# A change to a kernel

A Trainium2 kernel in raw Bass. Each change is traced through the code before it is run; then its result is given, and at the end why.

## The inputs

From the reference program:

~~~python
kernel_name = 'mk_adaln_d1_jaxref_r4_9f3fa3'
~~~

The reference program's inputs, by name, type and shape:

~~~text
L0_attn_x: float32 [1, 4096, 256]
L0_attn_mem: float32 [64, 256]
L0_attn_wq: float32 [256, 256]
L0_attn_wk: float32 [256, 256]
L0_attn_wv: float32 [256, 256]
L0_attn_wo: float32 [256, 256]
L0_attn_w1: float32 [1024, 256]
L0_attn_b1: float32 [1024]
L0_attn_w2: float32 [256, 1024]
L0_attn_b2: float32 [256]
L0_attn_lin1: float32 [256, 256]
L0_attn_lin2: float32 [256, 256]
L0_attn_alpha: float32 []
L0_attn_theta: float32 []
L0_ffn_wg: float32 [64, 256]
L0_ffn_shared_w1: float32 [1536, 256]
L0_ffn_shared_w2: float32 [256, 768]
L0_ffn_expert_w1: float32 [64, 1536, 256]
L0_ffn_expert_w2: float32 [64, 256, 768]
L0_c: float32 [1, 256]
L0_wmod: float32 [256, 1536]
~~~

## The kernel

This version passes the check below. Parts that the changes do not touch are left out, as marked.

~~~python
import math
from contextlib import ExitStack
import concourse.bass as bass
from concourse import mybir
F32 = mybir.dt.float32
F32R = mybir.dt.float32r
BF16 = mybir.dt.bfloat16
I32 = mybir.dt.int32
U32 = mybir.dt.uint32
ALU = mybir.AluOpType
ACT = mybir.ActivationFunctionType
AX = mybir.AxisListType.X
P = 128
D = 256
DC = D // P
HID = 1024
HC = HID // P
# ... lines 18 to 20 left out
TOKENS = 4096
TILES = TOKENS // P
CH = 512
TPC = CH // P
CHUNKS = TOKENS // CH
# ... lines 26 to 28 left out
FFN = 768
FC = FFN // P
CAP = 160
CAP_B = CAP - P
HALF = CAP // 2
ROW = D + E + 1
# ... lines 35 to 39 left out
def wait_past(engine, sem, value):
    if isinstance(value, int) and value <= 0:
        return
    engine.wait_ge(sem, value)
# ... lines 44 to 46 left out
def flat(a):
    names = "abcd"[:len(a.shape) - 1]
    return a.rearrange(f"p {' '.join(names)} -> p ({' '.join(names)})")
def mm_split(nc, out, w, x, first, last):
    pairs = ((w[0], x[0]), (w[0], x[1]), (w[1], x[0]))
    for i, (a, b) in enumerate(pairs):
        ins = nc.tensor.matmul(out, a, b, start=first and i == 0, stop=last and i == 2, skip_group_check=True)
    return ins
# ... lines 55 to 66 left out
def inverse_sqrt(dve, done, calls, y, var, t):
# ... lines 68 to 76 left out
    for k, op in enumerate(ops):
        op().then_inc(done, 1)
        dve.wait_ge(done, calls * RSQRT_OPS + k + 1)
def shared_buffers(nc, ctx, inner):
    def sb(where, name, shape, dt=F32):
        return where.enter_context(nc.sbuf_tensor(name, shape, dt))
    return {
        "mod": sb(ctx, "mod", [P, 6, D]),
        "ident": sb(ctx, "ident", [P, P]),
        "early": sb(ctx, "early", [P, HC * CH]),
        "last_row": sb(ctx, "last_row", [P, TPC, ROW]),
        "last_index": sb(ctx, "last_index", [P, TPC, TOPK], U32),
        "w1T": [sb(inner, f"w1T_{part}", [P, DC, HID], F32R) for part in ("high", "low")],
        "w2T": [sb(inner, f"w2T_{part}", [P, HC, D], F32R) for part in ("high", "low")],
        "b1c": sb(inner, "b1c", [P, HC]),
        "b2c": sb(inner, "b2c", [P, DC]),
        "pair": [sb(inner, f"pair_{part}", [P, HC, P], F32R) for part in ("high", "low")],
# ... lines 94 to 96 left out
def cut(pair, *at):
    return tuple(t[at] for t in pair)
def memory_stage(nc, T, buf, psum, S):
    with ExitStack() as ctx:
        def sb(name, shape, dt=F32):
            return ctx.enter_context(nc.sbuf_tensor("a_" + name, shape, dt))
        def split(name, shape):
            return sb(name + "_high", shape, F32R), sb(name + "_low", shape, F32R)
        w1T, w2T, mod, ident, b1c, b2c = (buf[k] for k in ("w1T", "w2T", "mod", "ident", "b1c", "b2c"))
        wqk = sb("wqk", [P, 2, DC, D])
        wv = split("wv", [P, DC, D])
        woT = sb("woT", [P, DC, D])
        w2n = split("w2n", [P, DC, HID])
# ... lines 110 to 132 left out
        xms = [split(f"xm{q}", [P, D]) for q in range(4)]
        xT = sb("xT", [P, DC, P])
        xTs = split("xT", [P, DC, P])
        qT = split("qT", [P, DC, P])
        kT = split("kT", [P, DC, 2, P])
# ... lines 138 to 149 left out
        h = flat(buf["last_row"][:])[:, 0:HID]
        e_sum = flat(buf["last_row"][:])[:, HID:HID + D]
        gp = sb("gp", [P, HID])
        hT = buf["pair"]
        e = sb("e", [P, D])
        es = [split(f"e{p}", [P, D]) for p in range(2)]
        eT = split("eT", [P, DC, P])
        with ExitStack() as at_first:
            raw = [at_first.enter_context(nc.sbuf_tensor(f"a_raw{i}", [P, HID], F32))[:] for i in range(8)]
        dzs = [split(f"dz{p}", [P, HID]) for p in range(2)]
        hsp = [split(f"h{p}", [P, HID]) for p in range(2)]
        dz_raw, h_raw, w2T_raw = raw[2:4], raw[6:8], raw[4:6]
        wmod = [a.rearrange("p (k n) -> p k n", k=DC) for a in raw[0:3]]
# ... lines 163 to 165 left out
        x_pre = [a.rearrange("p (t d) -> p t d", t=TPC)
                 for a in (dz_raw[1], h_raw[0], h_raw[1], dz_sum[:], raw[1], dz_raw[1], dz_raw[0], dz_raw[1])]
        def bank(b, n=CH):
            return psum[b][:, 0:n]
# ... lines 170 to 172 left out
        def mm(out, lhsT, rhs, first, last):
            return nc.tensor.matmul(out, lhsT, rhs, start=first, stop=last, skip_group_check=True)
# ... lines 175 to 190 left out
        def _(sp):
# ... lines 192 to 201 left out
            sp.dma_start(wmod[0], T["wmod"][:, :, 0:CH]).then_inc(S("wmod_in0"), 16)
# ... lines 203 to 208 left out
            for j in (1, 2):
                sp.dma_start(wmod[j], T["wmod"][:, :, j * CH:(j + 1) * CH]).then_inc(S(f"wmod_in{j}"), 16)
# ... lines 211 to 231 left out
            def clear_slots(i):
                part = bass.ds(i * CLEARED, CLEARED)
                for half, rows in enumerate((P, CAP_B)):
# ... lines 235 to 248 left out
            for half, rows in enumerate((P, CAP_B)):
# ... lines 250 to 262 left out
            sp.dma_start(first_xT(buf).rearrange("p (t d) -> p t d", t=TPC),
                         T["xT"][0:CH, :].rearrange("(t p) d -> p t d", p=P)).then_inc(S("xT_first"), 16)
# ... lines 265 to 270 left out
        def _(pool):
# ... lines 272 to 306 left out
            def weight_low(i, name, raw, pair):
                pool.wait_ge(S("w_high"), i)
                pool.tensor_tensor(flat(pair[1][:]), flat(raw[:]), flat(pair[0][:]).bitcast(F32), ALU.subtract)\
# ... lines 310 to 351 left out
        def _(act):
            act.wait_ge(S("cond_in"), 16)
            act.activation(cond_s[:], cond[:], ACT.Sigmoid).then_inc(S("cond_s"), 1)
            def weight_high(name, raw, high):
                act.wait_ge(S(name), 16)
                act.copy(high, raw).then_inc(S("w_high"), 1)
            def turned(n):
# ... lines 359 to 361 left out
                act.copy(flat(xT[:]), bank(6, D)).then_inc(S("xT"), 1)
                wait_past(act, S("z_mm"), 2 * n)
                act.copy(flat(xTs[0][:]), bank(6, D)).then_inc(S("xT_high"), 1)
# ... lines 365 to 369 left out
            def error_high(m, pm):
                act.wait_ge(S("e"), m + 1)
                wait_past(act, S("dW_mm"), 4 * m - 4 - 4 * pm)
                act.copy(es[pm][0][:], e[:]).then_inc(S("e_high"), 1)
                act.wait_ge(S("eT_mm"), m + 1)
                wait_past(act, S("dh_mm"), 2 * m)
                act.copy(flat(eT[0][:]), bank(2, D)).then_inc(S("eT_high"), 1)
                wait_past(act, S("swaT_out"), (m - 1) * 16)
                act.copy(flat(swaT[:]), psum[2][:, D:2 * D]).then_inc(S("swaT"), 1)
            def dz_high(m, pm):
# ... lines 380 to 386 left out
                elif not known(m, 2):
                    act.wait_ge(S("stats"), CHUNKS)
                for g in range(2):
                    act.wait_ge(S("dz"), 2 * m + g + 1)
                    act.copy(dzs[pm][0][:, g * CH:(g + 1) * CH], dz[:, g * CH:(g + 1) * CH])\
# ... lines 392 to 394 left out
            def body(n, q, pairs):
# ... lines 396 to 400 left out
                act.copy(flat(qT[0][:]), bank(0, D))
                act.copy(kT[0][:, :, p, :], psum[0][:, D:2 * D].rearrange("p (c t) -> p c t", c=DC))\
# ... lines 403 to 407 left out
                if known(n, 1):
                    act.wait_ge(S("v_mm"), n + 1)
                    wait_past(act, S("o_mm"), n)
                    act.copy(v[:, p, :], bank(1, D)).then_inc(S("v"), 1)
# ... lines 412 to 414 left out
                act.copy(xms[q][0][:], xm[:]).then_inc(S("xm_high"), 1)
# ... lines 416 to 424 left out
                if not known(n, 1):
                    act.wait_ge(S("v_mm"), n + 1)
                    act.copy(v[:, p, :], bank(1, D)).then_inc(S("v"), 1)
# ... lines 428 to 440 left out
                act.copy(flat(probT[:, 2:4, :, :]), bank(2)).then_inc(S("probT_hi"), 1)
                for g in range(2):
                    act.wait_ge(S("hT_mm"), 2 * n + g + 1)
                    wait_past(act, S("pred_mm"), n)
                    act.copy(flat(hT[0][:, 4 * g:4 * g + 4, :]), bank(3 + g)).then_inc(S("hT_high"), 1)
# ... lines 446 to 453 left out
                elif not known(n, 2):
                    act.wait_ge(S("stats"), 3)
                act.copy(hsp[p][0][:], h[:]).then_inc(S("h_high"), 1)
# ... lines 457 to 461 left out
                elif not known(n, 2):
# ... lines 463 to 467 left out
                act.copy(swa[:], psum[7][:, D:2 * D]).then_inc(S("swa"), 1)
# ... lines 469 to 475 left out
            act.copy(flat(hT[0][:]), first_xT(buf)).then_inc(S("xT_first_high"), 1)
            dz_high(LAST, 0)
            for j in range(4):
                act.wait_ge(S("dW"), 4 * (LAST - 1) + j + 1)
                k, part = j // 2, slice((j % 2) * CH, (j % 2 + 1) * CH)
                act.copy(w1T[0][:, k, part], dW1T[:, k, part]).then_inc(S("w_high"), 1)
            for g in range(4):
                act.wait_ge(S("w2T_mm"), g + 1)
                act.copy(flat(w2T[0][:, 2 * g:2 * g + 2, :]), bank(W2T_AT[g])).then_inc(S("w_high"), 1)
            act.wait_ge(S("w_high"), 14)
        @block.vector
        def _(dve):
            def weight_low(i, raw, pair):
                dve.wait_ge(S("w_high"), i)
                dve.tensor_tensor(pair[1], raw, pair[0].bitcast(F32), ALU.subtract).then_inc(S("w_low"), 1)
# ... lines 491 to 509 left out
            def deviations(call, chunks):
                cols = slice(chunks[0] * TPC, (chunks[-1] + 1) * TPC)
                dve.wait_ge(S("moments"), chunks[-1] + 1)
                inverse_sqrt(dve, S("rstd"), call, rstd[:, cols], moments[:, cols, 1], half[:, cols])
                dve.scalar_tensor_tensor(out=offset[:, cols], in0=moments[:, cols, 0], scalar=-1.0, in1=rstd[:, cols],
# ... lines 515 to 537 left out
            def grad_z(m):
# ... lines 539 to 542 left out
                for g in range(2):
                    dve.wait_ge(S("dh_mm"), 2 * m + g + 1)
                    dve.tensor_tensor(dz[:, g * CH:(g + 1) * CH], bank((7, 0)[g]), gp[:, g * CH:(g + 1) * CH],
                                      ALU.mult).then_inc(S("dz"), 1)
            def grad_z_low(m, pm):
                for g in range(2):
                    dve.wait_ge(S("dz_high"), 2 * m + g + 1)
                    c = slice(g * CH, (g + 1) * CH)
                    dve.tensor_tensor(dzs[pm][1][:, c], dz[:, c], dzs[pm][0][:, c].bitcast(F32), ALU.subtract)\
                       .then_inc(S("dz_low"), 1)
            def gather_dW(b, into, banks, js=range(4)):
                for j in js:
                    part = into[:, j // 2, (j % 2) * CH:(j % 2 + 1) * CH]
                    dve.wait_ge(S("dW_mm"), 4 * b + j + 1)
                    wait_past(dve, S("dW"), 4 * b + j - 7)
                    dve.tensor_tensor(part, part, bank(banks[j]), ALU.add).then_inc(S("dW"), 1)
# ... lines 559 to 561 left out
            def body(n, q, pairs):
# ... lines 563 to 590 left out
                for g in range(2):
# ... lines 592 to 594 left out
                    dve.tensor_tensor(zb[:, g * CH:(g + 1) * CH], bank(5 + g), b1row[:, g * CH:(g + 1) * CH], ALU.add)\
# ... lines 596 to 598 left out
                elif known(n, 2) and not known(n, 3):
# ... lines 600 to 627 left out
                for g in range(2):
                    if first:
                        weight_low(4 + g, w2T_raw[g], (halves(w2T[0])[g], halves(w2T[1])[g]))
                    dve.wait_ge(S("hT_high"), 2 * n + g + 1)
                    wait_past(dve, S("pred_mm"), n)
                    dve.tensor_tensor(flat(hT[1][:, 4 * g:4 * g + 4, :]), bank(3 + g),
                                      flat(hT[0][:, 4 * g:4 * g + 4, :]).bitcast(F32), ALU.subtract)\
                       .then_inc(S("hT_low"), 1)
# ... lines 636 to 649 left out
                elif not known(n, 2):
                    statistics(5)
                elif known(n, 3) and not known(n, 4):
                    deviations(1, range(1, CHUNKS))
# ... lines 654 to 675 left out
            dve.tensor_tensor(flat(hT[1][:]), first_xT(buf), flat(hT[0][:]).bitcast(F32), ALU.subtract)\
# ... lines 677 to 679 left out
            def w1_low(j):
                k, part = j // 2, slice((j % 2) * CH, (j % 2 + 1) * CH)
# ... lines 682 to 689 left out
            for b, at in ((b1c, slice(0, HC)), (b2c, slice(HC, HC + DC))):
                dve.scalar_tensor_tensor(out=b[:], in0=b[:], scalar=keep[:, 0:1], in1=psum[3][:, at],
# ... lines 692 to 695 left out
        def _(pe):
            pe.wait_ge(S("ident"), 1)
            def modulations(js):
                pe.wait_ge(S("cond_w"), 1)
                for j in js:
                    pe.wait_ge(S(f"wmod_in{j}"), 16)
                    for k in range(DC):
                        ins = mm(bank(MOD_BANK[j]), cond_w[:, k, :], wmod[j][:, k, :], k == 0, k == DC - 1)
# ... lines 704 to 720 left out
            def backward(m):
# ... lines 722 to 724 left out
                for g in range(2):
                    for k in range(DC):
                        ins = mm_split(nc, bank((7, 0)[g]), cut(eT, slice(None), k, slice(None)),
                                       cut(w2n, slice(None), k, slice(g * CH, (g + 1) * CH)), k == 0, k == DC - 1)
                    ins.then_inc(S("dh_mm"), 1)
            def gradient_w2(b, tiles, banks):
                pe.wait_ge(S("e_low"), b + len(tiles))
                pe.wait_ge(S("h_low"), b + len(tiles))
                for j in range(4):
                    yield j
                    for t in tiles:
                        ins = mm_split(nc, bank(banks[j]),
                                       cut(es[t], slice(None), slice((j // 2) * P, (j // 2 + 1) * P)),
                                       cut(hsp[t], slice(None), slice((j % 2) * CH, (j % 2 + 1) * CH)),
                                       t == tiles[0], t == tiles[-1])
                    ins.then_inc(S("dW_mm"), 1)
            def gradient_w1(b, tiles, banks):
                pe.wait_ge(S("xm_low"), b - 1 + len(tiles))
                pe.wait_ge(S("dz_low"), 2 * (b - 1 + len(tiles)))
                for j in range(4):
                    yield j
                    for t, at in enumerate(tiles):
                        ins = mm_split(nc, bank(banks[j]),
                                       cut(xms[at], slice(None), slice((j // 2) * P, (j // 2 + 1) * P)),
                                       cut(dzs[t], slice(None), slice((j % 2) * CH, (j % 2 + 1) * CH)),
                                       t == 0, at == tiles[-1])
                    ins.then_inc(S("dW_mm"), 1)
            def gradient(n, q):
# ... lines 753 to 756 left out
                for j in part:
                    if j == 0:
                        pe.wait_ge(S("v"), n + 1)
                    elif j == 1:
# ... lines 761 to 763 left out
            def values(n):
# ... lines 765 to 768 left out
                for k in range(DC):
                    ins = mm_split(nc, bank(1, D), cut(xTs, slice(None), k, slice(None)),
                                   cut(wv, slice(None), k, slice(None)), k == 0, k == DC - 1)
                ins.then_inc(S("v_mm"), 1)
            def hidden_layer(n, g, ks):
                for k in ks:
                    ins = mm_split(nc, bank(5 + g), cut(xTs, slice(None), k, slice(None)),
                                   cut(w1T, slice(None), k, slice(g * CH, (g + 1) * CH)), k == 0, k == DC - 1)
                if ks[-1] == DC - 1:
                    ins.then_inc(S("z_mm"), 1)
            def body(n, q, pairs):
# ... lines 780 to 784 left out
                for j in range(4):
                    for k in range(DC):
                        ins = mm(psum[0][:, j * P:(j + 1) * P], wqk[:, j // 2, k, (j % 2) * P:(j % 2 + 1) * P],
# ... lines 788 to 798 left out
                for c in range(DC):
                    for i, (left, right) in enumerate(((0, 0), (0, 1), (1, 0))):
                        for b in range(2):
                            rows = slice(b * DH, (b + 1) * DH)
                            ins = mm(psum[3 + b][:, c * D:(c + 1) * D], qT[left][rows, c, :], kT[right][rows, c, :, :],
# ... lines 804 to 845 left out
                for c in range(DC):
                    for t in range(2):
                        for b in range(2):
                            hd = 2 * c + b
                            ins = mm(psum[5][b * DH:(b + 1) * DH, c * P:(c + 1) * P],
# ... lines 851 to 855 left out
                for k in range(HC):
                    if k % 4 == 0:
                        pe.wait_ge(S("hT_low"), 2 * n + k // 4 + 1)
                        if first:
                            pe.wait_ge(S("w_low"), 4 + k // 4)
                    ins = mm_split(nc, bank(7, D), cut(hT, slice(None), k, slice(None)),
                                   cut(w2T, slice(None), k, slice(None)), k == 0, k == HC - 1)
# ... lines 863 to 866 left out
                for k in range(DC):
                    ins = mm(psum[7][:, D:2 * D], oT[:, k, :], woT[:, k, :], k == 0, k == DC - 1)
# ... lines 869 to 871 left out
            def last_w1(at, t, first, last):
                for j in range(4):
                    ins = mm_split(nc, bank(3 + j),
                                   cut(xms[at], slice(None), slice((j // 2) * P, (j // 2 + 1) * P)),
                                   cut(dzs[t], slice(None), slice((j % 2) * CH, (j % 2 + 1) * CH)), first, last)
# ... lines 877 to 904 left out
            for g in range(4):
                for j in (2 * g, 2 * g + 1):
                    ins = mm_split(nc, psum[W2T_AT[g]][:, (j % 2) * D:(j % 2 + 1) * D],
                                   cut(hsp[0], slice(None), slice(j * P, (j + 1) * P)),
                                   cut(es[0], slice(None), slice(None)), False, j % 2 == 1)
# ... lines 910 to 913 left out
            for j in range(HC):
                mm(psum[3][:, j:j + 1], dz_sum[:, j * P:(j + 1) * P], ones[:, 0:1], True, True)
            for j in range(DC):
                ins = mm(psum[3][:, HC + j:HC + j + 1], e_sum[:, j * P:(j + 1) * P], ones[:, 0:1], True, True)
            ins.then_inc(S("db_mm"), 1)
def token_stage(nc, T, buf, psum, S):
    with ExitStack() as ctx:
        def sb(name, shape, dt=F32):
            return ctx.enter_context(nc.sbuf_tensor("b_" + name, shape, dt))
        def split(name, shape):
            return sb(name + "_high", shape, F32R), sb(name + "_low", shape, F32R)
# ... lines 925 to 932 stand in the diff
        token = sb("token", [P, TPC], I32)
        carry = sb("carry", [P, E])
        xT = sb("xT", [P, TPC, D])
        xTs = [t[:].rearrange("p j n -> p (j n)").rearrange("p (t d) -> p t d", t=TPC) for t in buf["pair"]]
        swaT = sb("swaT", [P, TPC, D])
        hidden = buf["early"][:].rearrange("p (j n) -> p j n", j=HC)
        h2 = split("h2", [P, HC, CH])
        om = sb("om", [P, TPC, D])
        g1 = sb("g1", [P, TPC, D])
        g2 = sb("g2", [P, TPC, D])
        x = sb("x", [P, TPC, D])
        x2 = sb("x2", [P, TPC, D])
        stats = sb("stats", [P, TPC, 6])
        moments = sb("moments", [P, TPC, 2])
        rstd = sb("rstd", [P, TPC])
# ... lines 948 to 954 stand in the diff
        gsum = sb("gsum", [P, TPC])
        grec = sb("grec", [P, TPC])
        top = sb("top", [P, TPC, TOPK])
        rest = sb("rest", [P, TPC, E])
        chosen = sb("chosen", [P, TPC, E])
        chosen_b = sb("chosen_b", [P, TPC, E], BF16)
        wsum = sb("wsum", [P, TPC])
# ... lines 962 to 967 left out
        row = sb("row", [P, TPC, ROW])
        def bank(b, n=CH):
            return psum[b][:, 0:n]
        def mm(out, lhsT, rhs, first, last):
            return nc.tensor.matmul(out, lhsT, rhs, start=first, stop=last, skip_group_check=True)
        def wide(a, n):
            return a.unsqueeze(2).to_broadcast([P, TPC, n])
        def rows_of(a):
            return a.unsqueeze(1).to_broadcast([P, TPC, D])
        def block_of(a, k):
# ... lines 978 to 992 stand in the diff
        swaT_tiles = T["swaT"].rearrange("(c t p) d -> p (c t) d", p=P, t=TPC)
        out_rows = T["out"][0:TOKENS, :].rearrange("(c t p) d -> p (c t) d", p=P, t=TPC)
        BANK_Z = range(8)
        BANK_FIRST = [3, 4, 5, 6] + W2T_AT
        BANK_SH = [2, 3, 4, 5, 6, 7, 0, 1, 2, 3, 4, 5]
        BANK_END = [2, 3, 4, 5, 0, 1, 6, 7, 2, 3, 4, 5]
        LIST = 16 * TPC * TOPK
        block = ctx.enter_context(nc.Block())
        @block.sync
        def _(sp):
# ... lines 1003 to 1006 left out
                sp.dma_start(xT[:], xT_tiles[:, tiles(c), :]).then_inc(S("xT_in"), 16)
            def load_swaT(c):
                wait_past(sp, S("parts"), c)
                sp.dma_start(swaT[:], swaT_tiles[:, tiles(c), :]).then_inc(S("swaT_in"), 16)
            def load(c):
                wait_past(sp, S("x2"), c)
                sp.dma_start(x[:], x_rows[:, tiles(c), :]).then_inc(S("x_in"), 16)
# ... lines 1014 to 1028 stand in the diff
            with sp.Fori(1, CHUNKS - 2) as c:
                load_xT(c + 2)
                load_swaT(c + 1)
                store(c)
                load(c + 1)
            load_swaT(CHUNKS - 1)
# ... lines 1035 to 1041 stand in the diff
            sp.wait_ge(S("level0"), 16 * TPC)
            sp.dma_start(first_rows(buf), slot_rows(T, 0)).then_inc(S("x_first"), 16)
            sp.wait_ge(S("base_out"), 16 * (CHUNKS - 1))
            sp.wait_ge(S("w1_first"), 16)
            sp.wait_ge(S("x_first"), 16)
        @block.gpsimd
        def _(pool):
            pool.memset(before[:], 1.0)
# ... lines 1050 to 1056 left out
            pool.iota(token[:], pattern=[[P, TPC]], base=0, channel_multiplier=1).then_inc(S("route_const"), 1)
            def tokens(c, row):
                if not isinstance(c, int) or c > 1:
                    wait_apart(pool, S("row_out"), (c - 1) * LIST, S("passed_pool"))
                pool.tensor_copy(row[:, :, D + E:ROW].bitcast(I32), token[:].unsqueeze(2)).then_inc(S("row_id"), 1)
                wait_apart(pool, S("row_id"), c, S("passed_pool"))
                pool.tensor_scalar(token[:], token[:], float(CH), None, ALU.add).then_inc(S("token"), 1)
                wait_apart(pool, S("token"), c, S("passed_pool"))
            def scatter(c, row, index, ks, done):
                wait_apart(pool, S("weight"), c, S("passed_pool"))
                wait_apart(pool, S("row_x"), c, S("passed_pool"))
# ... lines 1068 to 1074 stand in the diff
                tokens(c, row)
                scatter(c, row, index, range(TOPK), lambda k: S("row_out"))
            tokens(CHUNKS, buf["last_row"])
            scatter(CHUNKS, buf["last_row"], buf["last_index"], range(HELD), lambda k: S(f"level{k}"))
            pool.wait_ge(S("row_out"), (CHUNKS - 1) * LIST)
            for k in range(HELD):
                pool.wait_ge(S(f"level{k}"), 16 * TPC)
        @block.scalar
        def _(act):
            def late(c):
                for g in range(2):
# ... lines 1086 to 1109 stand in the diff
                act.copy(xTs[0][:], xT[:]).then_inc(S("xT_high"), 1)
            def body(c, after, more):
# ... lines 1112 to 1118 stand in the diff
                        act.wait_ge(S("h2"), c * HC + j)
                        wait_past(act, S("om_mm"), 2 * c)
# ... lines 1121 to 1130 stand in the diff
                    copy_rows(c, hm, row)
                for g, (dst, banks) in enumerate(((g1, (5, 6)), (g2, (7, 0)))):
                    for m in range(DC):
                        act.wait_ge(S("lin_mm"), c * 4 + 2 * g + m + 1)
                        wait_past(act, S("mT_mm"), 2 * c)
                        if g == 1:
                            wait_past(act, S("base_out"), (c - 1) * 16)
                        act.activation(block_of(dst, m), by_tile(bank(banks[m])), ACT.Sigmoid)\
                           .then_inc(S("gated"), 1)
# ... lines 1140 to 1148 stand in the diff
            body(CHUNKS - 1, True, False)
            late(CHUNKS)
            act.copy(buf["last_row"][:, :, 0:D], hm_last[:]).then_inc(S("row_x"), 1)
            late_shared(CHUNKS, BANK_END)
        @block.vector
        def _(dve):
            def clamps():
                dve.tensor_scalar(mod[:, 4, :], mod[:, 4, :], 1.0, None, ALU.add)
                clamp = hm
                for j, g in enumerate((2, 5)):
# ... lines 1159 to 1168 left out
            dve.wait_ge(S("route_const"), 1)
            def low(out, raw, high):
                return dve.tensor_tensor(out, raw, high.bitcast(F32), ALU.subtract)
            def x_low(c):
                dve.wait_ge(S("xT_high"), c)
                low(xTs[1][:], xT[:], xTs[0][:]).then_inc(S("xT_low"), 1)
            def h2_low(c):
                for g in range(4):
                    dve.wait_ge(S("h2_high"), c * HC + 2 * g + 2)
                    part = slice(2 * g, 2 * g + 2)
                    low(flat(h2[1][:, part, :]), flat(hidden[:, part, :]), flat(h2[0][:, part, :]))\
                        .then_inc(S("h2_low"), 1)
            def route(c, row):
                lp = bank(2, TPC * E).rearrange("p (t e) -> p t e", t=TPC)
                dve.wait_ge(S("gate_mm"), c)
# ... lines 1184 to 1191 stand in the diff
                dve.reciprocal(grec[:], gsum[:]).then_inc(S("grec"), 1)
                dve.wait_ge(S("grec"), c)
                dve.tensor_tensor(gate[:], gate[:], wide(grec[:], E), ALU.mult).then_inc(S("gate"), 1)
                wait_apart(dve, S("gate"), c, S("passed_dve"))
                for t in range(TPC):
                    ins = dve.max(top[:, t, :], gate[:, t, :])
                ins.then_inc(S("top"), 1)
                wait_apart(dve, S("top"), c, S("passed_dve"))
# ... lines 1200 to 1210 left out
                if row is not buf["last_row"]:
                    wait_past(dve, S("row_out"), (c - 1) * LIST)
                dve.tensor_tensor(row[:, :, D:D + E], gate[:], wide(wrec[:], E), ALU.mult).then_inc(S("weight"), 1)
# ... lines 1214 to 1233 left out
                if index is not buf["last_index"]:
                    wait_past(dve, S("row_out"), (c - 1) * LIST)
                dve.tensor_scalar(index[:], slot8[:], -1.0, float(E * CAP), ALU.mult, ALU.add).then_inc(S("index"), 1)
            def merge(c):
                dve.wait_ge(S("gated"), 4 * c + 2)
                dve.tensor_tensor(g1[:], g1[:], swaT[:], ALU.mult)
                dve.wait_ge(S("gated"), 4 * c + 4)
# ... lines 1241 to 1249 stand in the diff
                    dve.wait_ge(S("sh_mm"), (c - 1) * 2 * FC + 2 * j + 2)
# ... lines 1251 to 1259 stand in the diff
                    dve.wait_ge(S("so_mm"), 2 * c - 1 + g)
                    if not isinstance(c, int) or c < CHUNKS:
                        wait_past(dve, S("base_out"), (c - 1) * 16)
                    dve.tensor_tensor(base[:, 2 * g:2 * g + 2, :], bank(6 + g).rearrange("p (t d) -> p t d", t=2),
                                      mod[:, 5, :].unsqueeze(1).to_broadcast([P, 2, D]), ALU.mult)\
                       .then_inc(S("base_raw"), 1)
                    dve.wait_ge(S("base_raw"), 2 * c - 1 + g)
# ... lines 1267 to 1300 left out
            def body(c, after, more):
                h2_low(c)
                if after:
                    route(c, row)
                for m in range(DC):
                    dve.wait_ge(S("om_mm"), 2 * c + m + 1)
                    wait_past(dve, S("parts"), c)
                    dve.tensor_scalar(block_of(om, m), by_tile(bank(3 + m)), b2c[:, m:m + 1], None, ALU.add)\
                       .then_inc(S("om"), 1)
                if after:
# ... lines 1311 to 1324 stand in the diff
                    if after:
                        base_rows(c, c + 1, x2)
                    residual(c, x2, hm, False)
                else:
                    residual(c, x2_last, hm_last, True)
                    shared(c, BANK_SH)
            for g in range(4):
                low(flat(w2T[1][:, 2 * g:2 * g + 2, :]), bank(W2T_AT[g]), flat(w2T[0][:, 2 * g:2 * g + 2, :]))\
# ... lines 1333 to 1336 left out
            with dve.Fori(2, CHUNKS - 1) as c:
                body(c, True, True)
            body(CHUNKS - 1, True, False)
            route(CHUNKS, buf["last_row"])
            base_rows(CHUNKS - 1, CHUNKS, x2)
            slots_of(CHUNKS, buf["last_index"])
            shared(CHUNKS, BANK_END)
            base_rows(CHUNKS, CHUNKS, x2_last, last_base(buf))
        @block.tensor
        def _(pe):
# ... lines 1347 to 1355 left out
            def gates(c):
                pe.wait_ge(S("hT"), 2 * c)
                for t in range(TPC):
                    for k in range(DC):
                        ins = mm(psum[2][:, t * E:(t + 1) * E], hT[:, k, t * P:(t + 1) * P], wgT[:, k, :],
                                 k == 0, k == DC - 1)
                ins.then_inc(S("gate_mm"), 1)
            def ranks(c):
                pe.wait_ge(S("chosen"), c)
                flat = chosen_b[:].rearrange("p t e -> p (t e)")
                mm(psum[1][:, 0:TPC * E], every[:], flat, True, True)
                mm(psum[1][:, D:D + TPC * E], before[:], flat, True, True).then_inc(S("rank_mm"), 1)
            def shared_up(c, banks, step):
                for i in range(2 * FC):
                    j, part = i // 2, i % 2
                    step(i)
                    if i >= 8:
# ... lines 1373 to 1394 stand in the diff
                if i == 1:
                    pe.wait_ge(S("om"), 2 * c + 2)
                if i in (3, 4, 5, 6):
                    pe.wait_ge(S("gated"), 4 * c + i - 2)
                if i == 7:
                    pe.wait_ge(S("carry"), c * TPC)
            def after_merge(c, i):
# ... lines 1402 to 1411 left out
            def gate_of_attention(c, m):
                for k in range(DC):
                    ins = mm(bank(5 + m), linT[:, 0, k, m * P:(m + 1) * P], block_of(swaT, k), k == 0, k == DC - 1)
                ins.then_inc(S("lin_mm"), 1)
            def body(c, after, last=False):
                if after:
                    pe.wait_ge(S("xT_low"), c)
                for j in range(HC):
                    if not after and j >= 4:
# ... lines 1421 to 1423 left out
                    if j == 6 and after:
                        wait_past(pe, S("base_raw"), 2 * c - 2)
                    for k in range(DC):
                        ins = mm_split(nc, bank((BANK_Z if after else BANK_FIRST)[j]), cut(w1T, slice(None), k, slice(j * P, (j + 1) * P)),
                                       [block_of(a, k) for a in xTs], k == 0, k == DC - 1)
                    ins.then_inc(S("z_mm"), 1)
                if not after:
                    pe.wait_ge(S("lin_in"), 16)
                pe.wait_ge(S("swaT_in"), 16 * (c + 1))
                pe.wait_ge(S("h2"), c * HC + 6)
                gate_of_attention(c, 0)
                if after:
                    turn_rows(c, hm)
                pe.wait_ge(S("h2"), c * HC + 7)
                gate_of_attention(c, 1)
                if after:
                    gates(c)
                pe.wait_ge(S("h2"), c * HC + 5)
                for m in range(DC):
                    for k in range(HC):
                        if m == 0 and k % 2 == 0:
                            pe.wait_ge(S("h2_low"), c * 4 + k // 2 + 1)
                        ins = mm_split(nc, bank(3 + m), cut(w2T, slice(None), k, slice(m * P, (m + 1) * P)),
                                       cut(h2, slice(None), k, slice(None)), k == 0, k == HC - 1)
                    ins.then_inc(S("om_mm"), 1)
                if after:
                    ranks(c)
                for k in range(DC):
                    pe.wait_ge(S("om"), 2 * c + k + 1)
                    for m in range(DC):
                        ins = mm(bank((7, 0)[m]), linT[:, 1, k, m * P:(m + 1) * P], block_of(om, k), k == 0, k == DC - 1)
                        if k == DC - 1:
# ... lines 1456 to 1462 stand in the diff
                for g in range(2):
                    for b in range(4):
                        t, k = 2 * g + b // 2, b % 2
                        ins = turn(psum[2 + g][:, b * P:(b + 1) * P], g1[:, t, k * P:(k + 1) * P])
                    ins.then_inc(S("mT_mm"), 1)
                if last:
# ... lines 1469 to 1476 stand in the diff
            body(CHUNKS - 1, True, last=True)
            pe.wait_ge(S("gT"), (CHUNKS - 2) * FC + 4)
# ... lines 1479 to 1488 stand in the diff
    return buf["early"][:, DC * 2 * FFN:DC * 2 * FFN + TPC * D].rearrange("p (t d) -> p t d", t=TPC)
def slot_rows(T, n):
    return T["slots"][bass.ds(n * CAP, CAP), :].rearrange("(h p) d -> p h d", h=2)
def scatter_rows(pool, T, row, index, ks, last_slot, done):
    for k in ks:
        for t in range(TPC):
            pool.indirect_dma_start(
                out=T["slots"], out_offset=bass.IndirectOffsetOnAxis(ap=index[:, t, k:k + 1], axis=0),
                in_=row[:, t, :], in_offset=None, bounds_check=last_slot, oob_is_err=False).then_inc(done(k), 16)
def expert_stage(nc, T, buf, psum, S):
    with ExitStack() as ctx:
        def sb(name, shape, dt=F32):
            return ctx.enter_context(nc.sbuf_tensor("c_" + name, shape, dt))
        mod, ident = buf["mod"], buf["ident"]
        w1 = [buf["early"][:, 0:DC * 2 * FFN].rearrange("p (k f) -> p k f", k=DC), sb("w1_1", [P, DC, 2 * FFN])]
        w2 = [sb(f"w2_{p}", [P, FC, D]) for p in range(2)]
        x = [first_rows(buf)] + [sb(f"x{q}", [HALF, 2, ROW])[:] for q in range(1, 4)]
        xT = [sb(f"xT{p}", [P, DC, CAP]) for p in range(2)]
        sil = sb("sil", [P, FC, CAP])
        gT = [sb(f"gT{p}", [P, FC, CAP]) for p in range(2)]
        yT = sb("yT", [P, DC, CAP])
        y = sb("y", [HALF, 2, D])
        H = FC // 2
        Y_BANK = (5, 7)
        def mm(out, lhsT, rhs, first, last):
            return nc.tensor.matmul(out, lhsT, rhs, start=first, stop=last, skip_group_check=True)
# ... lines 1515 to 1548 left out
        def _(act):
            def y_cols(n):
                for m in range(DC):
                    act.wait_ge(S("y_mm"), n + 1)
                    wait_past(act, S("yR_mm"), n)
                    ins = act.copy(yT[:, m, :], psum[Y_BANK[m]][:, 0:CAP])
                ins.then_inc(S("yT"), 1)
            def step(n, q, rows_in, weights_in):
# ... lines 1557 to 1559 left out
                act.copy(flat(xT[p][:]), psum[0][:, 0:DC * CAP]).then_inc(S("xT"), 1)
                if not isinstance(n, int) or n >= 1:
                    y_cols(n - 1)
                for g in range(2):
                    act.wait_ge(S("h_mm"), 4 * n + 2 * g + 1)
                    wait_past(act, S("gT"), 2 * n - 1 + g)
                    act.activation(flat(sil[:, g * H:(g + 1) * H, :]), psum[1 + 2 * g][:, 0:H * CAP], ACT.Silu)\
                       .then_inc(S("sil"), 1)
# ... lines 1568 to 1570 left out
        def _(dve):
# ... lines 1572 to 1579 left out
            def step(n, q, rows_in, weights_in):
                p = q % 2
                for g in range(2):
                    dve.wait_ge(S("sil"), 2 * n + g + 1)
                    dve.wait_ge(S("h_mm"), 4 * n + 2 * g + 2)
                    wait_past(dve, S("y_mm"), n - 1)
                    dve.tensor_tensor(flat(gT[p][:, g * H:(g + 1) * H, :]), psum[2 + 2 * g][:, 0:H * CAP],
                                      flat(sil[:, g * H:(g + 1) * H, :]), ALU.mult).then_inc(S("gT"), 1)
# ... lines 1588 to 1592 left out
        def _(pool):
            last_row = pool.to_reg(TOKENS + CAP - 1)
            def step(n, q, rows_in, weights_in):
                wait_past(pool, S("added"), n * 32)
                wait_apart(pool, S("y"), n + 1, S("passed_pool"))
                for h in range(2):
                    token = x[q][:, h, D + E:ROW].bitcast(U32)
                    pool.indirect_dma_start(
                        out=T["out"], out_offset=bass.IndirectOffsetOnAxis(ap=token, axis=0),
                        in_=y[:, h, :], in_offset=None, bounds_check=last_row, oob_is_err=True,
                        compute_op=ALU.add).then_inc(S("added"), 16)
            last_slot = pool.to_reg(E * CAP - 1)
            scatter_rows(pool, T, buf["last_row"], buf["last_index"], range(HELD, TOPK), last_slot,
# ... lines 1606 to 1610 left out
        def _(pe):
# ... lines 1612 to 1619 left out
            def up(n, p, weights_in):
                wait_past(pe, S(f"w1_in{p}"), (weights_in - (1 - p)) * 16)
                pe.wait_ge(S("xT"), n + 1)
                for g in range(2):
                    for part in range(2):
                        wait_past(pe, S("sil" if part == 0 else "gT"), 2 * n - 1 + g)
                        for j in range(H):
                            col = ((FC if part == 0 else 0) + g * H + j) * P
                            for k in range(DC):
                                ins = mm(psum[1 + 2 * g + part][:, j * CAP:(j + 1) * CAP], w1[p][:, k, col:col + P],
                                         xT[p][:, k, :], k == 0, k == DC - 1)
                        ins.then_inc(S("h_mm"), 1)
            def down(n, p, weights_in):
                pe.wait_ge(S(f"w2_in{p}"), weights_in * 16)
                wait_past(pe, S("yT"), n)
                for g in range(2):
                    pe.wait_ge(S("gT"), 2 * n + g + 1)
                    for m in range(DC):
                        for k in range(g * H, (g + 1) * H):
                            ins = mm(psum[Y_BANK[m]][:, 0:CAP], w2[p][:, k, m * P:(m + 1) * P], gT[p][:, k, :],
                                     k == 0, k == FC - 1)
# ... lines 1641 to 1661 left out
def build(nc, T):
# ... lines 1663 to 1666 left out
    with ExitStack() as ctx:
        psum = [ctx.enter_context(nc.psum_tensor(f"bank{b}", [P, CH], F32)) for b in range(8)]
# ... lines 1669 to 1673 left out
def kernel(**inputs):
# ... lines 1675 to 1678 left out
    def split(w):
        k, n = w.shape
        return np.ascontiguousarray(w.reshape(k // P, P, n).transpose(1, 0, 2))
    w = {k[len("L0_"):]: v for k, v in a.items()}
    e1, e2 = w["ffn_expert_w1"], w["ffn_expert_w2"]
    arrays = {
        "x": w["attn_x"].reshape(TOKENS, D),
        "mem": w["attn_mem"],
        "wqkT": np.ascontiguousarray(np.stack([split(w["attn_wq"].T), split(w["attn_wk"].T)], axis=1)),
        "wvT": split(w["attn_wv"].T),
        "woT": split(w["attn_wo"].T),
        "w1T": split(w["attn_w1"].T),
        "w2T": split(w["attn_w2"].T),
        "w2n": split(w["attn_w2"]),
# ... lines 1693 to 1698 left out
        "linT": np.ascontiguousarray(np.stack([split(w["attn_lin1"].T), split(w["attn_lin2"].T)], axis=1)),
        "wgT": split(w["ffn_wg"].T),
        "s1T": split(w["ffn_shared_w1"].T),
        "s2T": split(w["ffn_shared_w2"].T),
        "e1T": np.ascontiguousarray(e1.reshape(E, 2 * FFN, DC, P).transpose(0, 3, 2, 1)),
        "e2T": np.ascontiguousarray(e2.reshape(E, D, FC, P).transpose(0, 3, 2, 1)),
        "c": np.ascontiguousarray(w["c"].reshape(DC, P).T),
        "wmod": split(w["wmod"]),
    }
    nc = bacc.Bacc("TRN2", target_bir_lowering=False, num_devices=1)
    T = {k: nc.dram_tensor("in_" + k, v.shape, mybir.dt.from_np(v.dtype), kind="ExternalInput").ap()
# ... lines 1710 to 1717 left out
~~~

## The check

Each version is built for the chip and then run in the instruction-level simulator with its race detector on. The run must end, and the outputs must be finite and agree with the reference within bounds. A version can fail by a data race, a semaphore race, a deadlock, NaN or inf, wrong values, a read of memory that it has not written, or a refusal by the build. The simulator fills memory that was never written with NaN and refuses most reads of bytes that still belong to an earlier tile.

## Change 1, to the kernel above

~~~diff
--- before.py
+++ after.py
@@ -925,8 +925,9 @@
         w1T, w2T, mod, ident, b1c, b2c = (buf[k] for k in ("w1T", "w2T", "mod", "ident", "b1c", "b2c"))
         linT = sb("linT", [P, 2, DC, D])
         wgT = sb("wgT", [P, DC, E])
-        s1T = split("s1T", [P, DC, 2 * FFN])
-        s2T = split("s2T", [P, FC, D])
+        s1T = sb("s1T", [P, DC, 2 * FFN])
+        s2T = sb("s2T", [P, FC, D])
+        gT = sb("gT", [P, FC, CH])
         before = sb("before", [P, P], BF16)
         every = sb("every", [P, P], BF16)
         slot_base = sb("slot_base", [P, E])
@@ -948,7 +949,6 @@
         half = sb("half", [P, TPC])
         hm = sb("hm", [P, TPC, D])
         hT = sb("hT", [P, DC, CH])
-        hTs = split("hT", [P, DC, CH])
         lg = sb("lg", [P, TPC, E])
         lmax = sb("lmax", [P, TPC])
         gate = sb("gate", [P, TPC, E])
@@ -978,15 +978,8 @@
             return a[:, :, k * P:(k + 1) * P]
         def by_tile(a):
             return a.rearrange("p (t n) -> p t n", t=TPC)
-        gT, sil, gTs = hidden, [hidden[:, FC + p, :] for p in range(2)], h2
+        sil = [hidden[:, FC + p, :] for p in range(2)]
         x2_last, hm_last = xT, swaT
-        s1_flat = [flat(t[:]) for t in s1T]
-        s1_raw, at = [], 0
-        for t in (row, buf["last_row"], hT):
-            n = min(math.prod(t.shape[1:]), DC * 2 * FFN - at)
-            s1_raw.append((slice(at, at + n), flat(t[:])[:, 0:n]))
-            at += n
-        s2_raw = hidden[:, 0:FC // 2, :].rearrange("p j n -> p (j n)")
         base = g2
         x_rows = T["x"].rearrange("(c t p) d -> p (c t) d", p=P, t=TPC)
         xT_tiles = T["xT"].rearrange("(c t p) d -> p (c t) d", p=P, t=TPC)
@@ -1014,15 +1007,13 @@
             def store(c):
                 sp.wait_ge(S("base"), 2 * c)
                 sp.dma_start(out_rows[:, tiles(c - 1), :], base[:]).then_inc(S("base_out"), 16)
-            for cols, raw in s1_raw:
-                sp.dma_start(raw, T["s1T"].rearrange("p k n -> p (k n)")[:, cols]).then_inc(S("s1_in"), 16)
             load_swaT(0)
             sp.dma_start(linT[:], T["linT"]).then_inc(S("lin_in"), 16)
             sp.dma_start(wgT[:], T["wgT"]).then_inc(S("wg_in"), 16)
             load(0)
             load_xT(1)
-            sp.wait_ge(S("h2_low"), 4)
-            sp.dma_start(s2_raw, T["s2T"].rearrange("p k n -> p (k n)")).then_inc(S("s2_in"), 16)
+            sp.dma_start(s1T[:], T["s1T"]).then_inc(S("s1_in"), 16)
+            sp.dma_start(s2T[:], T["s2T"]).then_inc(S("s2_in"), 16)
             load_xT(2)
             load_swaT(1)
             load(1)
@@ -1035,7 +1026,7 @@
             store(CHUNKS - 2)
             load(CHUNKS - 1)
             store(CHUNKS - 1)
-            sp.wait_ge(S("gT_low"), CHUNKS * FC)
+            sp.wait_ge(S("h2_low"), 4 * CHUNKS)
             sp.dma_start(buf["early"][:, 0:DC * 2 * FFN], T["e1T"][0].rearrange("p k f -> p (k f)"))\
               .then_inc(S("w1_first"), 16)
             sp.wait_ge(S("row_out"), (CHUNKS - 1) * LIST)
@@ -1068,7 +1059,7 @@
                 wait_apart(pool, S("index"), c, S("passed_pool"))
                 scatter_rows(pool, T, row, index, ks, last_slot, done)
             last_slot = pool.to_reg(E * CAP - 1)
-            pool.wait_ge(S("s1_low"), len(s1_raw))
+            pool.wait_ge(S("route_const"), 1)
             tokens(1, row)
             scatter(1, row, index, range(TOPK), lambda k: S("row_out"))
             with pool.Fori(2, CHUNKS) as c:
@@ -1086,24 +1077,16 @@
                     act.wait_ge(S("hT_mm"), 2 * c - 1 + g)
                     act.copy(hT[:, :, g * D:(g + 1) * D],
                              bank(g).rearrange("p (k t) -> p k t", k=DC)).then_inc(S("hT"), 1)
-                act.wait_ge(S("hT"), 2 * c)
-                act.copy(flat(hTs[0][:]), flat(hT[:])).then_inc(S("hT_high"), 1)
                 act.wait_ge(S("lg"), c)
                 act.activation(gate[:], lg[:], ACT.Exp).then_inc(S("gate_exp"), 1)
             def copy_rows(c, hm, row):
                 wait_past(act, S("row_out"), (c - 1) * LIST)
                 act.copy(row[:, :, 0:D], hm[:]).then_inc(S("row_x"), 1)
             def late_shared(c, banks):
-                def high(j):
-                    act.wait_ge(S("gT"), (c - 1) * FC + j + 1)
-                    act.copy(gTs[0][:, j, :], gT[:, j, :]).then_inc(S("gT_high"), 1)
                 for j in range(FC):
                     act.wait_ge(S("sh_mm"), (c - 1) * 2 * FC + 2 * j + 1)
                     wait_past(act, S("gT"), (c - 1) * FC + max(j - 1, 0))
                     act.activation(sil[j % 2], bank(banks[2 * j]), ACT.Silu).then_inc(S("sil"), 1)
-                    if j > 0:
-                        high(j - 1)
-                high(FC - 1)
             def x_high(c):
                 act.wait_ge(S("xT_in"), 16 * c)
                 wait_past(act, S("z_mm"), c * HC)
@@ -1112,7 +1095,8 @@
                 for j in range(HC + 1):
                     if j < HC:
                         act.wait_ge(S("z_mm"), c * HC + j + 1)
-                        wait_past(act, S("so_mm"), 2 * (c - 1))
+                        if j >= FC:
+                            wait_past(act, S("gT"), FC * (c - 1))
                         act.activation(hidden[:, j, :], bank((BANK_Z if after else BANK_FIRST)[j]), ACT.Silu, bias=b1c[:, j:j + 1])\
                            .then_inc(S("h2"), 1)
                     if j > 0:
@@ -1121,10 +1105,6 @@
                         act.copy(h2[0][:, j - 1, :], hidden[:, j - 1, :]).then_inc(S("h2_high"), 1)
                 if after:
                     late(c)
-                if not after:
-                    act.wait_ge(S("s1_in"), 16 * len(s1_raw))
-                    for cols, raw in s1_raw:
-                        act.copy(s1_flat[0][:, cols], raw).then_inc(S("s1_high"), 1)
                 if more:
                     x_high(c + 1)
                 if after:
@@ -1140,9 +1120,6 @@
                 if after:
                     late_shared(c, BANK_SH)
             body(0, False, True)
-            act.wait_ge(S("s2_in"), 16)
-            act.copy(flat(s2T[0][:]), s2_raw).then_inc(S("s2_high"), 1)
-            act.wait_ge(S("s2_low"), 1)
             body(1, True, True)
             with act.Fori(2, CHUNKS - 1) as c:
                 body(c, True, True)
@@ -1184,8 +1161,6 @@
                 dve.tensor_reduce(lmax[:], lp, AX, ALU.max).then_inc(S("lmax"), 1)
                 dve.wait_ge(S("lmax"), c)
                 dve.tensor_tensor(lg[:], lp, wide(lmax[:], E), ALU.subtract).then_inc(S("lg"), 1)
-                dve.wait_ge(S("hT_high"), c)
-                low(flat(hTs[1][:]), flat(hT[:]), flat(hTs[0][:])).then_inc(S("hT_low"), 1)
                 dve.wait_ge(S("gate_exp"), c)
                 dve.tensor_reduce(gsum[:], gate[:], AX, ALU.add).then_inc(S("gsum"), 1)
                 dve.wait_ge(S("gsum"), c)
@@ -1241,9 +1216,6 @@
                 dve.tensor_tensor(g2[:], g2[:], om[:], ALU.mult).then_inc(S("parts"), 1)
                 dve.wait_ge(S("parts"), c + 1)
                 dve.tensor_tensor(g1[:], g1[:], g2[:], ALU.add).then_inc(S("merged"), 1)
-            def gT_low(c, j):
-                dve.wait_ge(S("gT_high"), (c - 1) * FC + j + 1)
-                low(gTs[1][:, j, :], gT[:, j, :], gTs[0][:, j, :]).then_inc(S("gT_low"), 1)
             def shared(c, banks):
                 for j in range(FC):
                     dve.wait_ge(S("sil"), (c - 1) * FC + j + 1)
@@ -1251,9 +1223,6 @@
                     wait_past(dve, S("so_mm"), (c - 1) * 2)
                     dve.tensor_tensor(gT[:, j, :], bank(banks[2 * j + 1]), sil[j % 2], ALU.mult)\
                        .then_inc(S("gT"), 1)
-                    if j > 0:
-                        gT_low(c, j - 1)
-                gT_low(c, FC - 1)
             def base_rows(c, merges, x2, base=base):
                 dve.wait_ge(S("merged"), merges)
                 for g in range(2):
@@ -1311,14 +1280,7 @@
                     slots_of(c, index)
                 if after and more:
                     shared(c, BANK_SH)
-                elif not after:
-                    for i, (cols, raw) in enumerate(s1_raw):
-                        dve.wait_ge(S("s1_high"), i + 1)
-                        low(s1_flat[1][:, cols], raw, s1_flat[0][:, cols]).then_inc(S("s1_low"), 1)
                 merge(c)
-                if not after:
-                    dve.wait_ge(S("s2_high"), 1)
-                    low(flat(s2T[1][:]), s2_raw, flat(s2T[0][:])).then_inc(S("s2_low"), 1)
                 if more:
                     x_low(c + 1)
                 if more:
@@ -1373,22 +1335,19 @@
                         pe.wait_ge(S("gT"), (c - 1) * FC + (i - 8) // 2 + 1)
                     col = (FC + j if part == 0 else j) * P
                     for k in range(DC):
-                        ins = mm_split(nc, bank(banks[i]), cut(s1T, slice(None), k, slice(col, col + P)),
-                                       cut(hTs, slice(None), k, slice(None)), k == 0, k == DC - 1)
+                        ins = mm(bank(banks[i]), s1T[:, k, col:col + P], hT[:, k, :], k == 0, k == DC - 1)
                     ins.then_inc(S("sh_mm"), 1)
-            def shared_down(c):
+            def shared_down(c, ready):
                 for g in range(2):
                     for t in range(2):
                         for k in range(FC):
                             if g == 0 and t == 0:
-                                pe.wait_ge(S("gT_low"), (c - 1) * FC + max(k, 2) + 1)
-                            ins = mm_split(nc, psum[6 + g][:, t * D:(t + 1) * D],
-                                           cut(gTs, slice(None), k, slice((2 * g + t) * P, (2 * g + t + 1) * P)),
-                                           cut(s2T, slice(None), k, slice(None)), k == 0, k == FC - 1)
+                                pe.wait_ge(S("gT"), (c - 1) * FC + max(k + 1, ready))
+                            ins = mm(psum[6 + g][:, t * D:(t + 1) * D], gT[:, k, (2 * g + t) * P:(2 * g + t + 1) * P],
+                                     s2T[:, k, :], k == 0, k == FC - 1)
                     ins.then_inc(S("so_mm"), 1)
             def routed(c):
                 pe.wait_ge(S("lg"), c)
-                pe.wait_ge(S("hT_low"), c)
             def amid(c, i):
                 if i == 0:
                     routed(c)
@@ -1456,7 +1415,7 @@
                             ins.then_inc(S("lin_mm"), 1)
                 if after and not last:
                     shared_up(c, BANK_SH, lambda i: amid(c, i))
-                    shared_down(c)
+                    shared_down(c, 3)
                 if last:
                     pe.wait_ge(S("lg"), c)
                 pe.wait_ge(S("merged"), c + 1)
@@ -1469,8 +1428,8 @@
                     shared_up(c, BANK_SH, lambda i: after_merge(c, i))
             body(0, False)
             pe.wait_ge(S("wg_in"), 16)
-            pe.wait_ge(S("s1_low"), len(s1_raw))
-            pe.wait_ge(S("s2_low"), 1)
+            pe.wait_ge(S("s1_in"), 16)
+            pe.wait_ge(S("s2_in"), 16)
             body(1, True)
             with pe.Fori(2, CHUNKS - 1) as c:
                 body(c, True)
@@ -1479,10 +1438,10 @@
             turn_rows(CHUNKS, hm_last)
             pe.wait_ge(S("gT"), (CHUNKS - 2) * FC + 5)
             gates(CHUNKS)
-            shared_down(CHUNKS - 1)
+            shared_down(CHUNKS - 1, 3)
             ranks(CHUNKS)
             shared_up(CHUNKS, BANK_END, lambda i: at_end(CHUNKS, i))
-            shared_down(CHUNKS)
+            shared_down(CHUNKS, 4)
 def first_rows(buf):
     return flat(buf["mod"][0:HALF, 0:3, :])[:, 0:2 * ROW].rearrange("p (h d) -> p h d", h=2)
 def last_base(buf):
~~~

### Trace

1. Hunks in order.
 - `s1T`, `s2T` become single F32 tensors, and a new `gT` [P, FC, CH] is allocated.
 - `hTs` is deleted.
 - `gT` leaves `hidden`, while `sil` stays on `hidden` rows 6 and 7. `gTs`, `s1_raw` and `s2_raw` go.
 - SP: the weights load directly, and the `h2_low` >= 4 wait goes. The `w1_first` load waits for `h2_low` >= 32 in place of `gT_low` >= 48.
 - Pool: `s1_low` is replaced by `route_const`.
 - ACT: the `hT_high`, `gT_high`, `s1_high` and `s2_high` copies go. The guard before `hidden[:, j, :]` changes from `so_mm` on every row to `gT` on rows 6 and 7.
 - DVE: all matching low parts go.
 - PE: `shared_up` and `shared_down` use plain fp32 `mm`. The wait in `shared_down` is `gT` with `max(k + 1, ready)`. `routed` loses `hT_low`, and two start waits become `s1_in` and `s2_in`.

2. Space. Removed per partition: 12288 (second s1T), 6144 (second s2T) and 8192 (both hTs). Added: 12288 for `gT`. The net is 14336 bytes less, so nothing tightens.

3. Operand legality. `s1T[:, k, col:col + P]` is 128 columns of F32, and `hT[:, k, :]` is 512 columns of F32. The output is 512 fp32, exactly one 2 KiB bank. `shared_down` has a 128-column stationary `gT` slice and 256 moving columns. Both operands of each matmul are F32. The largest col is (6+5)*128 = 1408, ending at 1536 = 2*FFN.

4. Who writes the new names first? `s1T` and `s2T` come from SP, 16 increments each. PE waits `s1_in` >= 16 and `s2_in` >= 16 before `body(1, True)`, the first body to call `shared_up`. The two loads precede `load_xT(2)`, so a guard on that later load cannot hold them back. The guard inside `load_xT` is left out and unchanged.

5. Can ACT overwrite `hidden` rows 0 to 5 while DVE still reads them in `h2_low`? The old `so_mm` wait is gone. In trip c, ACT waits `z_mm` >= 8c+j+1. PE issues those matmuls after body c-1, where `om_mm` waited `h2_low` up to (c-1)*4+4 = 4c. For c = 1 that is 4, for c = 4 it is 16, for c = 7 it is 28. Each `h2_low` increment follows `h2_high`, so ACT's own copies have finished too. The chain through PE orders every row.

6. Rows 6 and 7 also hold `sil`. ACT in body c waits `gT` >= 6(c-1): 0 for c = 1 (no earlier `sil`), 18 for c = 4, 36 for c = 7. DVE has completed exactly 6(c-1) gT writes before `shared(c)`, so the old `sil` has been read and the value is reachable before trip c. In the other direction, `late_shared(c)` writes `sil` after `sh_mm` of chunk c. PE issued it behind the `om_mm` groups of body c, which waited `h2_low` 4c+4. Within a chunk, j = 2 waits for one gT product, which frees `sil[0]`. Both directions hold.

7. `h2` no longer carries gTs. DVE writes `h2[1]` after `h2_high`, hence after the same wait.

8. `hT` is now read by `shared_up` itself; does ACT overwrite it too soon? `late(c)` writes after `hT_mm` >= 2c-1. The `turn_rows(c, hm)` that raises it stands in body c, after `shared_up(c-1)` of body c-1. At the end, `shared_up(7)` closes body 7, and `turn_rows(8, hm_last)` follows it. The Trainium skill's TensorE page says matmuls start and complete in program order, so `hT_mm` implies the old reads ended. For the read after write, `gates(c)` waits `hT` >= 2c on the same queue ahead of `shared_up(c)`, including `gates(8)`. Removing `hT_low` loses no protection; `lg` still guards bank 2 in `routed`.

9. The new `gT` buffer: DVE waits `so_mm` >= 2(c-1) before each write, 0 for c = 1, 12 for c = 7, 14 for c = 8. For c = 8, `shared_down(7)` is issued before `shared_up(8)`, so 14 is reachable. PE waits `gT` to 6(c-1)+6 at k = 5 of the first tile; the later tiles are behind it.

10. Banks 6 and 7 in `shared_down`. In `BANK_SH` they are entries 4 and 5, pair j = 2, consumed at gT 3 of the chunk. `ready` is 3, so k = 0 waits for 3. In `BANK_END` they are entries 6 and 7, pair j = 3, consumed at gT 4, and `ready` is 4. The silu read of the even bank precedes the DVE product through `sil`. Does the next body's z in banks 2 to 5 meet a live read? The k = 5 wait covers all six products. The final `turn_rows` on banks 0 and 1 waits for gT 40, which covers entries 6 and 7; `gates(8)` on bank 2 waits for 41, covering entry 8. The two t groups of a bank run one after another, so the second `start` does not disturb an unfinished sum.

11. The early expert load covers 3072 elements, rows 0 to 5. Eight bodies give 32 `h2_low` increments, the last after body 7's reads, so 32 is exact. Rows 6 and 7, still used as `sil` and by `last_base` (3072 to 4096), lie outside it. The final `base_rows` waits `so_mm` >= 15, which needs all 48 products, so the `sil` reads are over.

12. Pool: `s1_low` protected `row` and `last_row` while they staged raw weights; no DMA writes them now. `tokens(1, row)` needs `token`, and `route_const` >= 1 is the iota's own increment. Scatter still waits for weight, row_x and index.

13. Could a removed wait have a surviving counterpart? `s1_high`, `s1_low`, `s2_high`, `s2_low`, `hT_high`, `hT_low`, `gT_high` and `gT_low` have no printed waiter left. The bodies of `after_merge` and `at_end` are left out and unchanged; `routed` keeps its name. For ACT's body 1, losing `s2_low` leaves the `om_mm` and `z_mm` guards of steps 5 and 7.

14. Values: plain fp32 replaces the three-product split of the same operands, with the same transposed sense and block indices. The PE gets slower, but no result depends on that.

15. The riskiest access is ACT rewriting `hidden` rows 0 to 5 without a direct guard; it is closed by the `h2_low` waits in front of `om_mm`, then `z_mm`. The next is the `hT` rewrite, closed by `hT_mm` behind `shared_up`. No fault was found, so a pass is the forecast, with a small reserve for the left-out step functions.

Verdict before the run: it passes the check (chance of passing: 90 in 100).

### Result

The version passed the check. It also gave the right result on a Trainium2 chip.

## Why change 1 passed

A near version failed with a data race:

~~~text
RaceCondition: Single-core race (core 0)
READ(b_token) without proper synchronization with prior op WRITE(b_token) which is Pool instruction #268, but this READ is only synchronized with Pool instructions through #265.
Prior Instruction I-3944 :  PL Iota out=[dt.int32@b_token_set:[[4, 128], [1, 4]]] pattern=[[128, 4]] base=0 channel_multiplier=1  update:S[b_route_const]++1
Current Instruction I-3947 :  PL TensorCopy out=[dt.int32@b_row_set+320:[[1284, 128], [321, 4]]] in=[dt.int32@b_token_set:[[4, 128], [1, 4]]]  update:S[b_row_id]++1
~~~

From that version to this one:

~~~diff
--- before.py
+++ after.py
@@ -1060,4 +1060,5 @@
                 scatter_rows(pool, T, row, index, ks, last_slot, done)
             last_slot = pool.to_reg(E * CAP - 1)
+            pool.wait_ge(S("route_const"), 1)
             tokens(1, row)
             scatter(1, row, index, range(TOPK), lambda k: S("row_out"))
@@ -1337,10 +1338,10 @@
                         ins = mm(bank(banks[i]), s1T[:, k, col:col + P], hT[:, k, :], k == 0, k == DC - 1)
                     ins.then_inc(S("sh_mm"), 1)
-            def shared_down(c):
+            def shared_down(c, ready):
                 for g in range(2):
                     for t in range(2):
                         for k in range(FC):
                             if g == 0 and t == 0:
-                                pe.wait_ge(S("gT"), (c - 1) * FC + max(k, 2) + 1)
+                                pe.wait_ge(S("gT"), (c - 1) * FC + max(k + 1, ready))
                             ins = mm(psum[6 + g][:, t * D:(t + 1) * D], gT[:, k, (2 * g + t) * P:(2 * g + t + 1) * P],
                                      s2T[:, k, :], k == 0, k == FC - 1)
@@ -1415,5 +1416,5 @@
                 if after and not last:
                     shared_up(c, BANK_SH, lambda i: amid(c, i))
-                    shared_down(c)
+                    shared_down(c, 3)
                 if last:
                     pe.wait_ge(S("lg"), c)
@@ -1438,8 +1439,8 @@
             pe.wait_ge(S("gT"), (CHUNKS - 2) * FC + 5)
             gates(CHUNKS)
-            shared_down(CHUNKS - 1)
+            shared_down(CHUNKS - 1, 3)
             ranks(CHUNKS)
             shared_up(CHUNKS, BANK_END, lambda i: at_end(CHUNKS, i))
-            shared_down(CHUNKS)
+            shared_down(CHUNKS, 4)
 def first_rows(buf):
     return flat(buf["mod"][0:HALF, 0:3, :])[:, 0:2 * ROW].rearrange("p (h d) -> p h d", h=2)
~~~

In the kernel before the change, Pool waited on `s1_low` ahead of `tokens(1, row)`. DVE raises `s1_low` only after its own `dve.wait_ge(S("route_const"), 1)`, so that wait also ordered the first token copy behind the Iota. Removing the weight split removes `s1_low`. The line that now keeps the order is `pool.wait_ge(S("route_const"), 1)`, on the increment the Iota itself carries.

The near version lacks that line. It also differs in `shared_down`, where it waits for three products of the chunk in every call. With `BANK_END`, banks 6 and 7 are read until the fourth, and `ready` of 4 closes that; the message does not concern it. The message names the pair: Iota I-3944 writes `b_token` and updates `b_route_const`, and TensorCopy I-3947 reads it. The Iota is Pool instruction #268, and the read is synchronized only through #265. The rule that issue order on Pool does not count as completion comes from the message. The Trainium skill's GPSIMD page agrees that the next Pool instruction is not held back, but it describes stale reads where a different core wrote the partitions. Both instructions here cover partitions from 0, so each core would likely read what it wrote itself; the near version on a chip is not run.

Another risk, rewriting `hidden` rows 0 to 5, is held by the `h2_low` waits ahead of `om_mm`, and then by `z_mm`.

The trace in hindsight. The forecast was right. Step 12 decided it: it tied `token` to the Iota's own increment. It missed that the old `s1_low` also ordered the Iota through DVE, and step 15 ranked other accesses as riskier.

Step 13 is false in "have no printed waiter left": `memory_stage` still prints waits on `hT_high` and `hT_low`, with their own increments there. In `token_stage`, where the change removes them, none is printed.

Step 14's "The PE gets slower" is a guess that no printed run supports. Its counts and those of steps 2, 5, 6, 9 and 11 hold: 14336 bytes less, `h2_low` 32, `so_mm` 14 for chunk 8.

The pass settles the doubt about the left-out step functions for the simulator, and the chip run gave the right result.

To carry over. When a change removes a semaphore along with its stage, list what the wait also ordered through the other engine, such as an Iota read later on the same Pool queue, and check that a wait that covers that producer, directly or through another engine, or an explicit drain remains.
